# A change to a kernel

A Trainium2 kernel in raw Bass for eight cores. Each change is traced through the code before it is run; then its result is given, and at the end why.

## The inputs

From the reference program:

~~~python
kernel_name = 'mk_seq_preln_d1_jaxref_1024_5f565c'
def setup_inputs(seed: int = 0):
    np.random.seed(seed)
    _w = jnp.asarray
    def _L0_attn_setup():
        import jax, jax.numpy as jnp
        import numpy as np
        D_MODEL = 1024
        N_HEADS = 16
        DH = D_MODEL // N_HEADS
        B, T = (4, 2048)
        ROPE_BASE = 10000.0
        EPS = 1e-06
        def _rope(q, k, base=ROPE_BASE):
            half = q.shape[-1] // 2
            freqs = jnp.arange(half, dtype=q.dtype)
            inv_freq = base ** (-freqs / half)
            pos = jnp.arange(q.shape[2], dtype=q.dtype)
            ang = pos[:, None] * inv_freq[None, :]
            c = jnp.cos(ang)[None, None]
            s = jnp.sin(ang)[None, None]
            def rot(x):
                x1 = x[..., :half]
                x2 = x[..., half:2 * half]
                return jnp.concatenate([x1 * c - x2 * s, x1 * s + x2 * c], axis=-1)
            return (rot(q), rot(k))
        def _phi(x):
            return jax.nn.elu(x) + 1.0
        def _forward(x, Wq, Wk, Wv, Wo):
            Bx, Tx, D = x.shape
            H, dh = (N_HEADS, D // N_HEADS)
            q = (x @ Wq.T).reshape(Bx, Tx, H, dh).transpose(0, 2, 1, 3)
            k = (x @ Wk.T).reshape(Bx, Tx, H, dh).transpose(0, 2, 1, 3)
            v = (x @ Wv.T).reshape(Bx, Tx, H, dh).transpose(0, 2, 1, 3)
            q, k = _rope(q, k)
            q = _phi(q)
            k = _phi(k)
            qT = q.transpose(2, 0, 1, 3)
            kT = k.transpose(2, 0, 1, 3)
            vT = v.transpose(2, 0, 1, 3)
            def step(carry, qkv):
                K_sum, KV = carry
                q_t, k_t, v_t = qkv
                K_sum = K_sum + k_t
                KV = KV + k_t[..., :, None] * v_t[..., None, :]
                num = jnp.einsum('bhd,bhde->bhe', q_t, KV)
                den = jnp.maximum(jnp.einsum('bhd,bhd->bh', q_t, K_sum), EPS)
                return ((K_sum, KV), num / den[..., None])
            init = (jnp.zeros((Bx, H, dh), x.dtype), jnp.zeros((Bx, H, dh, dh), x.dtype))
            _, Y = jax.lax.scan(step, init, (qT, kT, vT))
            Y = Y.transpose(1, 0, 2, 3).reshape(Bx, Tx, D)
            return Y @ Wo.T
        key = jax.random.key(seed)
        kx, kq, kk, kv, ko = jax.random.split(key, 5)
        scale = 0.02
        return {'x': jax.random.normal(kx, (B, T, D_MODEL), jnp.float32), 'Wq': jax.random.normal(kq, (D_MODEL, D_MODEL), jnp.float32) * scale, 'Wk': jax.random.normal(kk, (D_MODEL, D_MODEL), jnp.float32) * scale, 'Wv': jax.random.normal(kv, (D_MODEL, D_MODEL), jnp.float32) * scale, 'Wo': jax.random.normal(ko, (D_MODEL, D_MODEL), jnp.float32) * scale}
    _L0_attn_in = _L0_attn_setup()
    def _L0_ffn_setup():
        import jax, jax.numpy as jnp
        import numpy as np
        key = jax.random.key(seed)
        kx, kw = jax.random.split(key)
        x = jax.random.normal(kx, (32, 4096, 1024), dtype=jnp.float32)
        weight = jax.random.normal(kw, (1024, 1024), dtype=jnp.float32) * 0.01
        return {'x': x, 'weight': weight}
    _L0_ffn_in = _L0_ffn_setup()
    _d = {
        "L0_attn_x": _L0_attn_in["x"],
        "L0_attn_Wq": _L0_attn_in["Wq"],
        "L0_attn_Wk": _L0_attn_in["Wk"],
        "L0_attn_Wv": _L0_attn_in["Wv"],
        "L0_attn_Wo": _L0_attn_in["Wo"],
        "L0_ffn_weight": _L0_ffn_in["weight"],
    }
    _x0 = _d["L0_attn_x"]
    _d["L0_attn_x"] = jax.random.normal(jax.random.fold_in(jax.random.key(seed), 1), (8, 4096, 1024), dtype=_x0.dtype)
    del _x0
    return _d
~~~

## The kernel

This version passes the check below. Parts that the changes do not touch are left out, as marked.

~~~python
import numpy as np
import ml_dtypes
import concourse.bass as bass
import concourse.mybir as mybir
from concourse.bass_utils import run_bass_kernel_spmd
from contextlib import ExitStack
F32 = mybir.dt.float32
BF16 = mybir.dt.bfloat16
AF = mybir.ActivationFunctionType
ALU = mybir.AluOpType
T_SEQ = 4096
D = 1024
H = 16
CH = 128
N = T_SEQ // CH
N_CORES = 8
EPS_LN = 1e-5
EPS_DEN = 1e-6
P0 = 3
I0 = 6
TE = 4
TF = 10
WS = 4
NX, NR = 4, 4
NV = 5
def bank_of(h):
    return 2 * (h // 8) + h % 2, h // 2 % 4
V_FIRST = {2: 0, 0: 1, 1: 2}
def qk_done(c, half=1):
    return 2 * c + half + 1
def v_rank(c):
    return V_FIRST.get(c, c)
def v_done(c, half=1):
    return qk_done(v_rank(c), half)
def v_T_done(n):
    return (n > 2) + (n > 3) + (n > 8)
def unit(c, part):
    return c + 4 * part if c < 4 else c + 4
Y_HEADS = [2 * a for a in range(7)] + [2 * a + 1 for a in range(7)] + [14, 15]
SLOT7 = 130
def has(c):
    return 0 <= c < N
def build_program():
    nc = bass.Bass("TRN2", target_bir_lowering=False)
    x_d = nc.dram_tensor("x", [T_SEQ, D], F32, kind="ExternalInput").ap()
    wq_d = nc.dram_tensor("wqT", [D, D], F32, kind="ExternalInput").ap()
    wk_d = nc.dram_tensor("wkT", [D, D], F32, kind="ExternalInput").ap()
    wv_d = nc.dram_tensor("wvT", [D, D], F32, kind="ExternalInput").ap()
    wo_d = nc.dram_tensor("woT", [D, D], F32, kind="ExternalInput").ap()
    wf_d = nc.dram_tensor("wfT", [D, D], F32, kind="ExternalInput").ap()
    tabC_d = nc.dram_tensor("tabC", [128, N * 32], BF16, kind="ExternalInput").ap()
    tabS_d = nc.dram_tensor("tabS", [128, N * 64], BF16, kind="ExternalInput").ap()
    mask_d = nc.dram_tensor("mask", [128, 128], BF16, kind="ExternalInput").ap()
    ident_d = nc.dram_tensor("ident", [128, 128], BF16, kind="ExternalInput").ap()
    out_d = nc.dram_tensor("out", [T_SEQ, D], F32, kind="ExternalOutput").ap()
    with ExitStack() as es:
        def sb(name, shape, dt=BF16):
            return es.enter_context(nc.sbuf_tensor(name, shape, dt))
        def ps(name, shape, dt=F32):
            return es.enter_context(nc.psum_tensor(name, shape, dt))
        def sem(name):
            return es.enter_context(nc.semaphore(name))
        wq, wk, wv, wo, wf = [sb(n, [128, 8 * D]) for n in ("wq", "wk", "wv", "wo", "wf")]
# ... lines 64 to 70 left out
        ln1T = [sb(f"lnAT{i}", [128, 8, 128]) for i in range(4)]
# ... lines 72 to 74 left out
        rot = sb("rot", [128, 2 * D])
        phi = [sb(f"phi{i}", [128, 2 * D]) for i in range(3)]
        qT = [sb(f"qT{i}", [128, 8, 128]) for i in range(3)]
        kT = [sb(f"kT{i}", [128, 8, 128]) for i in range(2)]
        vaug = [sb(f"vaug{i}", [128, H * 65]) for i in range(NV)]
        Asb = [sb(f"Asb{i}", [128, H * 128]) for i in range(2)]
        KVs = [sb(f"KVs{i}", [128, 9 * 65]) for i in range(2)]
        Ysb = [sb(f"Ysb{i}", [128, D]) for i in range(2)]
        YT = [sb(f"YT{i}", [128, 8, 128]) for i in range(4)]
# ... lines 84 to 92 left out
        R = ps("R", [128, 8 * 512])
# ... lines 94 to 99 left out
        s_last = sem("st_last")
        d_1T, d_2T, d_qT, d_kT, d_YT = [[sem(f"d_{n}{i}") for i in range(2)]
                                        for n in ("1T", "2T", "qT", "kT", "YT")]
        d_2L = [sem(f"d_2L{i}") for i in range(4)]
        p_T, p_q, p_k, p_v, p_wo, p_ff, p_A, p_Y, p_kv = [
            sem(f"p_{n}") for n in ("T", "q", "k", "v", "wo", "ff", "A", "Y", "kv")]
        a_T, a_sign, a_q, a_k, a_v, a_A, a_kvs, a_ex = [
            sem(f"a_{n}") for n in ("T", "sign", "q", "k", "v", "A", "kvs", "ex")]
        a_lnv, a_rstd, a_ln1, a_ln2 = [sem(f"a_{n}") for n in ("lnv", "rstd", "ln1", "ln2")]
        v_init, v_T, v_bn, v_aggr, v_nmr, v_den, v_y, v_clr, v_rope, v_phi, v_mask, v_res1, v_res2 = [
            sem(f"v_{n}") for n in ("init", "T", "bn", "aggr", "nmr", "den", "y", "clr", "rope",
                                    "phi", "mask", "res1", "res2")]
        block = es.enter_context(nc.Block())
        def slot(c):
            return 16 * (c // 2 + 1)
        def slot1(c):
            return 16 * ((c - 5) // 2 + 1)
        def slotq(c):
            return 16 * (c // 2)
        T_LN = {0: 0, 1: 1, 2: 2, 3: 3, 4: 8}
        T_Q = {0: 4, 1: 5}
        T_K = {0: 6, 1: 7}
        ITER = range(I0, N)
        WO_BANK = {N - 4: 4, N - 2: 4, N - 1: 2}
        FF_BANK = {N - 5: 0, N - 4: 0, N - 3: 4, N - 2: 6, N - 1: 2}
        def landed2(c):
            return (d_2L[c - N + 4], 16) if c >= N - 4 else (d_2T[c % 2], slot(c))
        def x_first(c):
            return xr[c] if c < NR else xs[c % NX]
        def x_buf(c):
            return xs[c % NX] if c >= N - NX else xr[c % NR]
        def ln2_buf(c):
            return ln1[c % 2] if c >= N - 4 else ln2
        def ln2T_buf(c):
            return ln1T[c % 4] if c >= N - 4 else ln2T[c % 2]
        def bank(b):
            return R[:, b * 512:(b + 1) * 512]
        kva, kvb = bank(6), bank(7)
        def y_cols(slot_of_y):
            o = (4, 5, 7)[slot_of_y // 7] * 512 + slot_of_y % 7 * 65
            return R[:, o:o + 65]
        @block.tensor
        def _(pe):
            def proj_half(b, lhs, w, half, done):
                for k in range(8):
                    m = pe.matmul(bank(b), lhs[:, k, :],
                                  w[:, k * D + half * 512:k * D + half * 512 + 512],
                                  start=(k == 0), stop=(k == 7))
                m.then_inc(done, 1)
# ... lines 149 to 159 left out
            def ln_transpose(c):
                pe.wait_ge(a_ln1, c + 1)
                transpose(T_LN[c], ln1[c % 2])
            def q_transpose(c):
                pe.wait_ge(v_phi, unit(c, 0) + 1)
                transpose(T_Q[c], phi[c % 3][:, 0:D])
            def k_transpose(c):
                pe.wait_ge(v_phi, unit(c, 1) + 1)
                transpose(T_K[c], phi[c % 3][:, D:2 * D])
# ... lines 169 to 186 left out
            def kv_slot(a, par):
                rows = slice(64 * par, 64 * par + 64)
                return kva[rows, a * 65:a * 65 + 65] if a < 7 else kvb[rows, SLOT7:SLOT7 + 65]
            def scores_ready(c):
                if c < 2:
                    pe.wait_ge(a_T, T_K[c] + 1)
                else:
                    pe.wait_ge(d_qT[c % 2], slotq(c))
                    pe.wait_ge(d_kT[c % 2], slotq(c))
            def scores(c):
                for g in range(2):
                    for j in range(4):
                        a = 4 * g + j
                        for par in range(2):
                            rows = slice(64 * par, 64 * par + 64)
                            m = pe.matmul(
                                R[:, (2 * g + par) * 512 + j * 128:
                                  (2 * g + par) * 512 + j * 128 + 128],
                                kT[c % 2][rows, a, :], qT[c % 3][rows, a, :],
                                start=True, stop=True, skip_group_check=True)
                    m.then_inc(p_A, 1)
# ... lines 208 to 214 left out
            def update_ready(c):
                if c > 0:
                    pe.wait_ge(a_kvs, 3 * c)
                    pe.wait_ge(v_clr, c)
                pe.wait_ge(v_phi, unit(c, 1) + 1)
            def update(c):
                va = vaug[c % NV]
                for a in range(8):
                    for par in range(2):
                        h = 2 * a + par
                        m = pe.matmul(kv_slot(a, par),
                                      phi[c % 3][:, D + h * 64:D + h * 64 + 64],
                                      va[:, h * 65:h * 65 + 65],
                                      start=False, stop=(c == N - 2), skip_group_check=True)
                m.then_inc(p_kv, 1)
            def from_state(c):
                KV = KVs[c % 2]
                for a in range(7):
                    for par in range(2):
                        rows = slice(64 * par, 64 * par + 64)
                        pe.matmul(y_cols(7 * par + a), qT[c % 3][rows, a, :],
                                  KV[rows, a * 65:a * 65 + 65],
                                  start=(a == 0), stop=False, skip_group_check=True)
                pe.matmul(kvb[:, 0:130], qT[c % 3][:, 7, :], KV[:, 455:585],
                          start=False, stop=False, skip_group_check=True)
            def from_chunk(c):
                va = vaug[c % NV]
                for n, h in enumerate(Y_HEADS):
                    b, j = bank_of(h)
                    m = pe.matmul(y_cols(n), Asb[c % 2][:, (4 * b + j) * 128:(4 * b + j) * 128 + 128],
                                  va[:, h * 65:h * 65 + 65],
                                  start=(c == 0 and n in (0, 7)), stop=(n in (6, 13)),
                                  skip_group_check=True)
                m.then_inc(p_Y, 1)
            def wo_proj(c, free=None, first=0):
                b = WO_BANK.get(c, 0)
                pe.wait_ge(d_YT[c % 2], slot(c))
                for half in range(2):
                    if free:
                        pe.wait_ge(free, first + half)
                    proj_half(b + half, YT[c % 4], wo, half, p_wo)
            def ffn(c, free=None, first=0):
                b = FF_BANK.get(c, 2)
                pe.wait_ge(*landed2(c))
                for half in range(2):
                    if free:
                        pe.wait_ge(free, first + half)
                    proj_half(b + half, ln2T_buf(c), wf, half, p_ff)
            def warm_up(n):
                for _ in range(n):
                    pe.matmul(bank(3), KVs[0][:, 0:128], KVs[0][:, 0:512],
                              start=True, stop=True, skip_group_check=True)
# ... lines 267 to 288 left out
            for a in (1, 2):
                first_slice(wk, "wk", a, (0, 1, 2), p_k)
            pe.wait_ge(a_q, qk_done(3))
            q_transpose(0)
            first_slice(wk, "wk", 3, (0, 1), p_k)
# ... lines 294 to 300 left out
            for a in (1, 2):
                first_slice(wv, "wv", a, (0, 1, 2), p_v)
            pe.wait_ge(a_k, qk_done(3))
            k_transpose(0)
            first_slice(wv, "wv", 3, (2, 0), p_v)
            k_transpose(1)
            first_slice(wv, "wv", 3, (1,), p_v)
            for half in range(2):
                pe.wait_ge(a_v, v_done(2, half))
                proj_half(4 + half, ln1T[3], wv, half, p_v)
            ln_transpose(4)
            scores_ready(0)
            pe.wait_ge(a_v, v_done(1))
            scores(0)
            pe.wait_ge(a_T, T_LN[4] + 1)
            pe.wait_ge(v_T, v_T_done(9))
            for half in range(2):
                pe.wait_ge(a_v, v_done(3, half))
                proj_half(4 + half, ln1T[0], wq, half, p_q)
            zero_state()
# ... lines 321 to 325 left out
            scores(1)
            pe.wait_ge(a_q, qk_done(4))
            pe.wait_ge(v_mask, 1)
            from_chunk(0)
            for half in range(2):
                pe.wait_ge(a_A, 4 + half + 1)
                proj_half(half, ln1T[0], wk, half, p_k)
            pe.wait_ge(v_y, 2 * (1))
            for half in range(2):
                proj_half(4 + half, ln1T[0], wv, half, p_v)
            update_ready(1)
            scores_ready(2)
            pe.wait_ge(a_A, 8)
            pe.wait_ge(a_k, qk_done(4))
            update(1)
            scores(2)
            pe.wait_ge(a_v, v_done(4))
            from_state(1)
            pe.wait_ge(v_mask, 2)
            from_chunk(1)
            pe.wait_ge(d_1T[1], slot1(5))
            for half in range(2):
                pe.wait_ge(a_A, 8 + half + 1)
                proj_half(half, ln1T[1], wq, half, p_q)
            for half in range(2):
                pe.wait_ge(a_A, 8 + half + 3)
                proj_half(2 + half, ln1T[1], wk, half, p_k)
            update_ready(2)
            scores_ready(3)
            pe.wait_ge(v_y, 2 * (2))
            pe.wait_ge(a_q, qk_done(5))
            update(2)
            pe.wait_ge(a_k, qk_done(5))
            scores(3)
            from_state(2)
            pe.wait_ge(v_mask, 3)
            from_chunk(2)
            for a in range(WS):
                pe.wait_ge(s_w["wo"][a], 16)
            wo_proj(0, a_A, 13)
            pe.wait_ge(v_y, 2 * (3))
            for half in range(2):
                proj_half(4 + half, ln1T[1], wv, half, p_v)
            update_ready(3)
            scores_ready(4)
            pe.wait_ge(a_A, 16)
            pe.wait_ge(v_res1, 2)
            update(3)
            scores(4)
            pe.wait_ge(a_v, v_done(5))
            from_state(3)
            pe.wait_ge(v_mask, 4)
            from_chunk(3)
            for i in ITER:
                qb, kb = (0, 2) if i == I0 else (4, 0)
                pe.wait_ge(d_1T[i % 2], slot1(i))
                for half in range(2):
                    if i == I0:
                        pe.wait_ge(a_A, 4 * (i - 2) + half + 1)
                    else:
                        pe.wait_ge(v_y, 2 * (i - 2))
                    proj_half(qb + half, ln1T[i % 4], wq, half, p_q)
                for half in range(2):
                    if i == I0:
                        pe.wait_ge(a_A, 4 * (i - 2) + half + 3)
                    else:
                        pe.wait_ge(v_res1, 2 * (i - 6) + half + 1)
                    proj_half(kb + half, ln1T[i % 4], wk, half, p_k)
                if i == I0:
                    pe.wait_ge(v_y, 2 * (i - 2))
                else:
                    pe.wait_ge(a_q, qk_done(i, 0))
                proj_half(4, ln1T[i % 4], wv, 0, p_v)
                pe.wait_ge(a_q, qk_done(i))
                update_ready(i - 2)
                scores_ready(i - 1)
                pe.wait_ge(v_mask, i - 1)
                pe.wait_ge(a_A, 4 * (i - 1))
                if i > I0 + 1:
                    pe.wait_ge(v_res2, 2 * (i - 7))
                proj_half(5, ln1T[i % 4], wv, 1, p_v)
                pe.wait_ge(a_k, qk_done(i))
                update(i - 2)
                scores(i - 1)
                pe.wait_ge(a_v, v_done(i))
                from_state(i - 2)
                from_chunk(i - 2)
                wo_proj(i - 5, a_A, 4 * (i - 1) + 1)
                if i == I0 + 1:
                    pe.wait_ge(a_sign, WS)
                if has(i - 7):
                    ffn(i - 7, a_A, 4 * (i - 1) + 3)
            wo_proj(N - 5, v_res1, 2 * (N - 6) + 1)
            ffn(N - 7, v_res2, 2 * (N - 8) + 1)
            pe.wait_ge(v_y, 2 * (N - 2))
            wo_proj(N - 4)
            update_ready(N - 2)
            scores_ready(N - 1)
            pe.wait_ge(v_mask, N - 1)
            pe.wait_ge(a_A, 4 * (N - 1))
            pe.wait_ge(v_res1, 2 * (N - 4))
            pe.wait_ge(v_res2, 2 * (N - 6))
            update(N - 2)
            scores(N - 1)
            pe.wait_ge(v_res1, 2 * (N - 3))
            from_state(N - 2)
            from_chunk(N - 2)
            wo_proj(N - 3, a_A, 4 * (N - 1) + 1)
            ffn(N - 6, a_A, 4 * (N - 1) + 3)
            pe.wait_ge(v_y, 2 * (N - 1))
            pe.wait_ge(a_kvs, 3 * (N - 1))
            pe.wait_ge(v_clr, N - 1)
# ... lines 438 to 440 left out
            ffn(N - 5, v_res1, 2 * (N - 3) + 1)
            pe.wait_ge(v_y, 2 * N)
            wo_proj(N - 2)
            wo_proj(N - 1, v_res2, 2 * (N - 6) + 1)
            ffn(N - 4, v_res2, 2 * (N - 5) + 1)
            ffn(N - 3, v_res1, 2 * (N - 2) + 1)
            ffn(N - 2)
            ffn(N - 1, v_res1, 2 * (N - 1) + 1)
        @block.vector
        def _(ve):
            n_bn = n_aggr = 0
            Ra = R[:, 4 * 512:6 * 512].rearrange("p (b w) -> p b w", w=512)
            Ra = Ra[:, :, 0:455].rearrange("p b (j e) -> p b j e", e=65)
            Rc = kvb[:, 0:130].rearrange("p (j e) -> p j e", e=65)
            def divide(c):
                ve.wait_ge(p_Y, c + 1)
                ve.tensor_scalar(out=den[:, 0:14].rearrange("p (b j) -> p b j", j=7),
                                 in0=Ra[:, :, :, 64], scalar1=EPS_DEN, scalar2=None,
                                 op0=ALU.max).then_inc(v_den, 1)
                ve.tensor_scalar(out=den[:, 14:16], in0=Rc[:, :, 64], scalar1=EPS_DEN,
                                 scalar2=None, op0=ALU.max).then_inc(v_den, 1)
                ve.wait_ge(v_den, 3 * c + 2)
                ve.reciprocal(rden[:], den[:]).then_inc(v_den, 1)
                ve.wait_ge(v_den, 3 * c + 3)
                if c > 1:
                    ve.wait_ge(d_YT[c % 2], slot(c - 2))
                ve.tensor_tensor(
                    out=Ysb[c % 2][:, 0:896].rearrange("p (b j e) -> p b j e", b=2, e=64),
                    in0=Ra[:, :, :, 0:64],
                    in1=rden[:, 0:14].rearrange("p (b j) -> p b j", j=7)
                    .unsqueeze(3).broadcast_to([128, 2, 7, 64]),
                    op=ALU.mult).then_inc(v_y, 1)
                ve.tensor_tensor(
                    out=Ysb[c % 2][:, 896:1024].rearrange("p (j e) -> p j e", e=64),
                    in0=Rc[:, :, 0:64],
                    in1=rden[:, 14:16].unsqueeze(2).broadcast_to([128, 2, 64]),
                    op=ALU.mult).then_inc(v_y, 1)
                if c < N - 1:
                    ve.wait_ge(v_y, 2 * c + 2)
                    ve.memset(kvb[:, 0:130], 0.0).then_inc(v_clr, 1)
# ... lines 481 to 518 left out
            def ln_stats(c1, c2):
                ln_moments(c1, c2)
                ln_bias(c1, c2)
            def cols_of(c, part):
                u = unit(c, part)
                if c < 4:
                    return slice(part * D, (part + 1) * D), slice(u % 2 * D, (u % 2 + 1) * D)
                return slice(0, 2 * D), slice(0, 2 * D)
            def rope_products(c, part=0):
# ... lines 528 to 540 left out
                if part == 0:
                    ve.wait_ge(a_q, qk_done(c))
                if part == 1 or c >= 4:
                    ve.wait_ge(a_k, qk_done(c))
                if c >= 4:
                    ve.wait_ge(v_phi, u)
# ... lines 547 to 560 left out
            def rope_parts(c, part=0):
                own, turned = cols_of(c, part)
                t, r, u = qk[c % 3][:, own], rot[:, turned], unit(c, part)
                ve.wait_ge(v_rope, 5 * u + 2)
                ve.tensor_tensor(out=r, in0=r, in1=t, op=ALU.add).then_inc(v_rope, 1)
                ve.wait_ge(v_rope, 5 * u + 3)
                ve.tensor_scalar(out=t, in0=r, scalar1=0.0, scalar2=None,
                                 op0=ALU.min).then_inc(v_rope, 1)
                ve.wait_ge(v_rope, 5 * u + 4)
                ve.tensor_scalar(out=r, in0=r, scalar1=0.0, scalar2=None,
                                 op0=ALU.max).then_inc(v_rope, 1)
            def rope(c):
                rope_products(c)
                rope_parts(c)
            def feature(c, part=0):
                own, turned = cols_of(c, part)
                u = unit(c, part)
                ve.wait_ge(a_ex, u + 1)
                ve.wait_ge(v_rope, 5 * u + 5)
                if c >= 5:
                    ve.wait_ge(p_kv, c - 2)
                    ve.wait_ge(d_qT[(c - 3) % 2], slotq(c - 3))
                    ve.wait_ge(d_kT[(c - 3) % 2], slotq(c - 3))
                elif c == 4 or (c == 3 and part == 1):
                    ve.wait_ge(p_kv, c - 2)
                    ve.wait_ge(p_T, 2 * (T_K[c - 3] + 1))
                elif c == 3:
                    ve.wait_ge(p_T, 2 * (T_Q[0] + 1))
                ve.tensor_tensor(out=phi[c % 3][:, own], in0=rot[:, turned],
                                 in1=qk[c % 3][:, own], op=ALU.add).then_inc(v_phi, 1)
            def causal(c):
                if c == 0:
                    ve.wait_ge(s_t["mask"], 16)
                ve.wait_ge(a_A, 4 * (c + 1))
                av = Asb[c % 2][:].rearrange("p (h t) -> p h t", t=128)
                ve.tensor_tensor(out=av, in0=av,
                                 in1=maskt[:].unsqueeze(1).broadcast_to([128, H, 128]),
                                 op=ALU.mult).then_inc(v_mask, 1)
            def t_evict(n, dst):
                ve.wait_ge(p_T, 2 * n + 2)
                src = kvb
                ve.tensor_copy(out=dst[:, 4:8, :],
                               in_=src.rearrange("p (k t) -> p k t", t=128)).then_inc(v_T, 1)
            ve.memset(KVs[0][:], 0.0)
            ve.memset(epsc[:], EPS_LN)
            ve.memset(mv[:], 1.0)
            ve.drain().then_inc(v_init, 1)
            for i in range(NV):
                ve.memset(vaug[i][:].rearrange("p (h e) -> p h e", e=65)[:, :, 64], 1.0)
            ve.memset(KVs[1][:], 0.0)
            ve.drain().then_inc(v_init, 1)
            def residual1(c):
                if NR <= c < N - NX:
                    ve.wait_ge(s_r[c % NR], 16 * (c // NR))
                for half in range(2):
                    cs = slice(half * 512, (half + 1) * 512)
                    ve.wait_ge(p_wo, 2 * c + half + 1)
                    ve.tensor_tensor(out=x_buf(c)[:, cs], in0=bank(WO_BANK.get(c, 0) + half),
                                     in1=x_buf(c)[:, cs], op=ALU.add).then_inc(v_res1, 1)
            def residual2(c):
                ve.wait_ge(a_ln2, c + 1)
                for half in range(2):
                    cs = slice(half * 512, (half + 1) * 512)
                    ve.wait_ge(p_ff, 2 * c + half + 1)
                    ve.tensor_tensor(out=x_buf(c)[:, cs], in0=bank(FF_BANK.get(c, 2) + half),
                                     in1=x_buf(c)[:, cs], op=ALU.add).then_inc(v_res2, 1)
            ln_stats(0, -1)
            ln_stats(1, -1)
# ... lines 629 to 668 left out
            causal(2)
            rope_products(5)
            ln_bias(6, -1)
            divide(2)
            rope_parts(5)
            residual1(0)
            causal(3)
            feature(5)
            divide(3)
            causal(4)
            for i in ITER:
                ln_stats(i + 1, i - 6)
                rope(i)
                divide(i - 2)
                causal(i - 1)
                residual1(i - 5)
                feature(i)
                if has(i - 7):
                    residual2(i - 7)
            ln_stats(N + 1, N - 6)
            residual1(N - 5)
            ln_stats(N + 2, N - 5)
            residual2(N - 7)
# ... lines 692 to 698 left out
            ln_stats(N + 4, N - 3)
            residual2(N - 5)
            residual1(N - 2)
            ln_stats(N + 5, N - 2)
            residual1(N - 1)
            ln_stats(N + 6, N - 1)
            for c in range(N - 4, N):
                residual2(c)
        @block.scalar
        def _(ac):
            n_aggr = 0
            def ln_rstd(c1, c2):
                nonlocal n_aggr
                step = c1
                n_aggr += has(c1) + has(c2)
                ac.wait_ge(v_aggr, n_aggr)
                if step > 0:
                    ac.wait_ge(v_nmr, step)
                ac.activation(lnv[:], mv[:].rearrange("p (l s) -> p l s", s=2)[:, :, 1],
                              AF.Ln, bias=epsc[:]).then_inc(a_lnv, 1)
                ac.wait_ge(a_lnv, step + 1)
                if has(c1 - 1):
                    ac.wait_ge(a_ln1, c1)
                if has(c2 - 1):
                    ac.wait_ge(a_ln2, c2)
                ac.activation(rstd[:], lnv[:], AF.Exp, scale=-0.5).then_inc(a_rstd, 1)
            def ln_first(c):
                ac.wait_ge(v_nmr, c + 1)
                if 2 <= c < 7:
                    ac.wait_ge(p_T, 2 * (T_LN[c - 2] + 1))
                elif c >= 7:
                    ac.wait_ge(d_1T[c % 2], slot1(c - 2))
                ac.activation(ln1[c % 2][:], x_first(c)[:], AF.Identity, bias=nmr[:, 0:1],
                              scale=rstd[:, 0:1]).then_inc(a_ln1, 1)
            def ln_second(c):
                ac.wait_ge(v_nmr, c + 8)
                if 0 < c < N - 4:
                    ac.wait_ge(*landed2(c - 1))
                elif c >= N - 2:
                    ac.wait_ge(*landed2(c - 2))
                elif c >= N - 4:
                    ac.wait_ge(d_1T[c % 2], slot1(c + 2))
                ac.activation(ln2_buf(c)[:], x_buf(c)[:], AF.Identity, bias=nmr[:, 1:2],
                              scale=rstd[:, 1:2]).then_inc(a_ln2, 1)
            def t_evict_all(n, dst):
                ac.wait_ge(p_T, 2 * n + 2)
                b = 4 if n == 1 else 6
                ac.copy(dst[:], R[:, b * 512:(b + 2) * 512]
                        .rearrange("p (k t) -> p k t", t=128)).then_inc(a_T, 1)
            def t_evict(n, dst):
                ac.wait_ge(p_T, 2 * n + 1)
                src = kva
                ac.copy(dst[:, 0:4, :],
                        src.rearrange("p (k t) -> p k t", t=128)).then_inc(a_T, 1)
            def evict_q(c, b):
                if has(c - 3):
                    ac.wait_ge(v_phi, unit(c - 3, 0) + 1)
                for half in range(2):
                    ac.wait_ge(p_q, 2 * c + half + 1)
                    ac.copy(qk[c % 3][:, half * 512:half * 512 + 512],
                            bank(b + half)).then_inc(a_q, 1)
            def evict_k(c, b):
                if has(c - 3):
                    ac.wait_ge(v_phi, unit(c - 3, 1) + 1)
                for half in range(2):
                    ac.wait_ge(p_k, 2 * c + half + 1)
                    ac.copy(qk[c % 3][:, D + half * 512:D + half * 512 + 512],
                            bank(b + half)).then_inc(a_k, 1)
            def evict_v(c, b):
                vv = vaug[c % NV][:].rearrange("p (h e) -> p h e", e=65)
                if has(c - NV):
                    ac.wait_ge(p_Y, c - NV + 1)
                for half in range(2):
                    ac.wait_ge(p_v, 2 * v_rank(c) + half + 1)
                    ac.copy(vv[:, half * 8:half * 8 + 8, 0:64],
                            bank(b + half).rearrange("p (h e) -> p h e",
                                                     e=64)).then_inc(a_v, 1)
            def exponent(c, part=0):
                u = unit(c, part)
                own = slice(part * D, (part + 1) * D) if c < 4 else slice(0, 2 * D)
                ac.wait_ge(v_rope, 5 * u + 4)
                ac.activation(qk[c % 3][:, own], qk[c % 3][:, own], AF.Exp).then_inc(a_ex, 1)
            def state(c):
                KV = KVs[c % 2]
                ac.wait_ge(p_kv, c)
                if has(c - 2):
                    ac.wait_ge(p_Y, c - 1)
                ac.copy(KV[:, 0:455], kva[:, 0:455]).then_inc(a_kvs, 1)
            def state_last(c):
                ac.wait_ge(v_clr, c)
                for par in range(2):
                    rows = slice(64 * par, 64 * par + 64)
                    ac.copy(KVs[c % 2][rows, 455 + 65 * par:520 + 65 * par],
                            kvb[rows, SLOT7:SLOT7 + 65]).then_inc(a_kvs, 1)
            def evict_A(c):
                if has(c - 2):
                    ac.wait_ge(p_Y, c - 1)
                for g in range(2):
                    ac.wait_ge(p_A, 2 * c + g + 1)
                    for b in (2 * g, 2 * g + 1):
                        ac.copy(Asb[c % 2][:, b * 512:(b + 1) * 512], bank(b)).then_inc(a_A, 1)
            def sign(a):
                ac.wait_ge(s_w["wf"][a], 16)
                cols = slice(a * 2 * D, (a + 1) * 2 * D)
                ac.sign(wf[:, cols], wf[:, cols]).then_inc(a_sign, 1)
# ... lines 804 to 826 left out
            evict_k(1, 2)
            exponent(3, 0)
            evict_k(2, 4)
            exponent(0, 1)
            exponent(1, 1)
            evict_k(3, 6)
            ln_rstd(4, -1)
            t_evict_all(6, kT[0])
            evict_v(2, 4)
            ln_first(4)
            t_evict_all(7, kT[1])
            evict_v(0, 0)
            evict_v(1, 2)
            evict_v(3, 4)
            t_evict(8, ln1T[0])
            exponent(2, 1)
            ln_rstd(5, -1)
            evict_A(0)
            evict_q(4, 4)
            ln_first(5)
            evict_A(1)
            exponent(3, 1)
            state(1)
            evict_k(4, 0)
            state_last(1)
            evict_v(4, 4)
            evict_A(2)
            exponent(4)
            state(2)
            evict_q(5, 0)
            state_last(2)
            evict_k(5, 2)
            ln_rstd(6, -1)
            evict_A(3)
            state(3)
            ln_first(6)
            state_last(3)
            exponent(5)
            evict_v(5, 4)
            evict_A(4)
            state(4)
            sign(0)
            sign(1)
            state_last(4)
            for i in ITER:
# ... lines 872 to 902 left out
        def _(gp):
            def load_w(dst, src, name, a):
                gp.dma_start(out=dst[:, a * 2 * D:(a + 1) * 2 * D].rearrange("p (k o) -> p k o", k=2),
                             in_=src[a * 256:(a + 1) * 256, :]
                             .rearrange("(k p) o -> p k o", p=128)).then_inc(s_w[name][a], 16)
            def load_x(c):
                if c >= NR + NX:
                    gp.wait_ge(a_ln1, c - NX + 1)
                gp.dma_start(out=xs[c % NX][:],
                             in_=x_d[c * 128:(c + 1) * 128, :]).then_inc(s_x[c % NX], 16)
            def load_second(c):
                gp.dma_start(out=xr[c][:],
                             in_=x_d[c * 128:(c + 1) * 128, :]).then_inc(s_x0[c], 16)
            def load_r(c):
                gp.wait_ge(s_out[c % NR], 16 * (c // NR))
                gp.dma_start(out=xr[c % NR][:],
                             in_=x_d[c * 128:(c + 1) * 128, :]).then_inc(s_r[c % NR], 16)
            def store(c):
                gp.wait_ge(v_res2, 2 * (c + 1))
                gp.dma_start(out=out_d[c * 128:(c + 1) * 128, :],
                             in_=x_buf(c)[:]).then_inc(s_out[c % NR], 16)
            for a in range(WS):
                load_w(wq, wq_d, "wq", a)
                if a == 2:
                    load_second(3)
            for a in range(WS):
                load_w(wk, wk_d, "wk", a)
            for a in range(WS - 1):
                load_w(wv, wv_d, "wv", a)
            load_x(4)
            load_w(wv, wv_d, "wv", 3)
            load_x(5)
            for a in range(WS):
                load_w(wo, wo_d, "wo", a)
            load_x(6)
            for a in range(2):
                load_w(wf, wf_d, "wf", a)
            gp.wait_ge(d_kT[1], slotq(3))
            load_w(wf, wf_d, "wf", 2)
            load_x(7)
            gp.wait_ge(d_kT[0], slotq(4))
            load_w(wf, wf_d, "wf", 3)
            load_x(8)
            for i in range(I0, N + 4):
                if i < N:
                    gp.wait_ge(d_kT[(i - 1) % 2], slotq(i - 1))
                if has(i - 8):
                    store(i - 8)
                if has(i + 3):
                    load_x(i + 3)
                if NR <= i - 4 < N - NX:
                    load_r(i - 4)
            for j in range(NR):
                gp.wait_ge(s_out[j], 16 * (N // NR - 1))
        @block.sync
        def _(sy):
            def transpose_q(c):
                sy.wait_ge(v_phi, unit(c, 0) + 1)
                if c == 3:
                    sy.wait_ge(p_A, 2)
                elif has(c - 3):
                    sy.wait_ge(p_Y, c - 2)
                sy.dma_start_transpose(qT[c % 3][:], phi[c % 3][:, 0:D]).then_inc(d_qT[c % 2], 16)
            def transpose_k(c):
                sy.wait_ge(v_phi, unit(c, 1) + 1)
                sy.wait_ge(p_A, 2 * (c - 1))
                sy.dma_start_transpose(kT[c % 2][:],
                                       phi[c % 3][:, D:2 * D]).then_inc(d_kT[c % 2], 16)
            def transpose_qk(c):
                transpose_q(c)
                transpose_k(c)
            def transpose_y(c):
                sy.wait_ge(v_y, 2 * (c + 1))
                if has(c - 4):
                    sy.wait_ge(p_wo, 2 * (c - 3))
                sy.dma_start_transpose(YT[c % 4][:], Ysb[c % 2][:]).then_inc(d_YT[c % 2], 16)
            def load_first(c):
                sy.dma_start(out=xr[c][:],
                             in_=x_d[c * 128:(c + 1) * 128, :]).then_inc(s_x0[c], 16)
# ... lines 982 to 988 left out
            def transpose_ln1(c):
                sy.wait_ge(a_ln1, c + 1)
                sy.wait_ge(p_v, max(2 * P0, 2 * (c - 3)))
                sy.dma_start_transpose(ln1T[c % 4][:], ln1[c % 2][:]).then_inc(d_1T[c % 2], 16)
            def transpose_ln2(c):
                sy.wait_ge(a_ln2, c + 1)
                if has(c - 2) and c < N - 4:
                    sy.wait_ge(p_ff, 2 * (c - 1))
                elif c >= N - 4:
                    sy.wait_ge(p_v, 2 * (c + 1))
                sy.dma_start_transpose(ln2T_buf(c)[:], ln2_buf(c)[:]).then_inc(landed2(c)[0], 16)
            def load_tables(a, b, n):
                sy.dma_start(out=tabC[:, a * 32:b * 32],
                             in_=tabC_d[:, a * 32:b * 32]).then_inc(s_t["tabC" + n], 16)
                sy.dma_start(out=tabS[:, a * 64:b * 64],
                             in_=tabS_d[:, a * 64:b * 64]).then_inc(s_t["tabS" + n], 16)
            transpose_q(2)
            sy.wait_ge(v_phi, unit(0, 1) + 1)
            load_tables(TE, TF, "1")
            transpose_k(2)
# ... lines 1009 to 1018 left out
            for i in ITER:
                if has(i + 1):
                    transpose_ln1(i + 1)
                if i == N - 1:
                    transpose_ln2(i - 6)
                    transpose_y(i - 2)
                else:
                    transpose_y(i - 2)
                    transpose_ln2(i - 6)
                transpose_qk(i)
                if i == I0 + 1:
                    load_tables(TF, N, "2")
            transpose_ln2(N - 6)
            transpose_ln2(N - 5)
            transpose_y(N - 2)
            transpose_ln2(N - 4)
            transpose_y(N - 1)
            for c in (N - 3, N - 2, N - 1):
                transpose_ln2(c)
            for c in range(N - NR, N - 1):
                sy.wait_ge(v_res2, 2 * (c + 1))
                sy.dma_start(out=out_d[c * 128:(c + 1) * 128, :],
                             in_=x_buf(c)[:]).then_inc(s_last, 16)
            for half in range(2):
                cs = slice(half * 512, (half + 1) * 512)
                sy.wait_ge(v_res2, 2 * (N - 1) + half + 1)
                sy.dma_start(out=out_d[(N - 1) * 128:N * 128, cs],
                             in_=x_buf(N - 1)[:, cs]).then_inc(s_last, 16)
            sy.wait_ge(s_last, 16 * (NR + 1))
    return nc
def _host_tables():
    inv = 10000.0 ** (-np.arange(32, dtype=np.float64) / 32.0)
    ang = np.arange(T_SEQ, dtype=np.float64)[:, None] * inv[None, :]
    C, S = np.cos(ang), np.sin(ang)
    SS = np.concatenate([-S, S], axis=1)
    C = C.reshape(N, 128, 32).transpose(1, 0, 2).reshape(128, N * 32)
    SS = SS.reshape(N, 128, 64).transpose(1, 0, 2).reshape(128, N * 64)
    mask = (np.arange(128)[:, None] <= np.arange(128)[None, :]).astype(np.float64)
    bf = ml_dtypes.bfloat16
    return C.astype(bf), SS.astype(bf), mask.astype(bf), np.eye(128).astype(bf)
# ... lines 1059 to 1069 left out
    for core in range(N_CORES):
# ... lines 1071 to 1079 left out
~~~

## The check

Each version is built for the chip and then run in the instruction-level simulator with its race detector on. The run must end, and the outputs must be finite and agree with the reference within bounds. A version can fail by a data race, a semaphore race, a deadlock, NaN or inf, wrong values, a read of memory that it has not written, or a refusal by the build. The simulator fills memory that was never written with NaN and refuses most reads of bytes that still belong to an earlier tile.

## Change 1, to the kernel above

~~~diff
--- before.py
+++ after.py
@@ -36,7 +36,8 @@
     return (n > 2) + (n > 3) + (n > 8)
 def unit(c, part):
     return c + 4 * part if c < 4 else c + 4
-Y_HEADS = [2 * a for a in range(7)] + [2 * a + 1 for a in range(7)] + [14, 15]
+Y_HEADS = [1, 0, 2, 4, 6, 8, 10, 3, 5, 7, 9, 11, 13, 12, 14, 15]
+STATE_PAIRS = [(14, 1), (0, 3), (2, 5), (4, 7), (6, 9), (8, 11), (10, 13), (12, 15)]
 SLOT7 = 130
 def has(c):
     return 0 <= c < N
@@ -120,6 +121,7 @@
         T_Q = {0: 4, 1: 5}
         T_K = {0: 6, 1: 7}
         ITER = range(I0, N)
+        LAST_COLS = [slice(0, 512), slice(512, 768), slice(768, 1024)]
         WO_BANK = {N - 4: 4, N - 2: 4, N - 1: 2}
         FF_BANK = {N - 5: 0, N - 4: 0, N - 3: 4, N - 2: 6, N - 1: 2}
         def landed2(c):
@@ -227,16 +229,19 @@
                                       va[:, h * 65:h * 65 + 65],
                                       start=False, stop=(c == N - 2), skip_group_check=True)
                 m.then_inc(p_kv, 1)
-            def from_state(c):
+            def from_state(c, free=None, count=0):
                 KV = KVs[c % 2]
-                for a in range(7):
-                    for par in range(2):
+                for n, pair in enumerate(STATE_PAIRS):
+                    if free and n == 1:
+                        pe.wait_ge(free, count)
+                    for h in pair:
+                        a, par = h // 2, h % 2
                         rows = slice(64 * par, 64 * par + 64)
-                        pe.matmul(y_cols(7 * par + a), qT[c % 3][rows, a, :],
-                                  KV[rows, a * 65:a * 65 + 65],
-                                  start=(a == 0), stop=False, skip_group_check=True)
-                pe.matmul(kvb[:, 0:130], qT[c % 3][:, 7, :], KV[:, 455:585],
-                          start=False, stop=False, skip_group_check=True)
+                        cols = a * 65 if a < 7 else 455 + 65 * par
+                        y = Y_HEADS.index(h)
+                        out = y_cols(y) if a < 7 else kvb[:, 65 * par:65 * par + 65]
+                        pe.matmul(out, qT[c % 3][rows, a, :], KV[rows, cols:cols + 65],
+                                  start=(y in (0, 7)), stop=False, skip_group_check=True)
             def from_chunk(c):
                 va = vaug[c % NV]
                 for n, h in enumerate(Y_HEADS):
@@ -308,7 +313,8 @@
             for half in range(2):
                 pe.wait_ge(a_v, v_done(2, half))
                 proj_half(4 + half, ln1T[3], wv, half, p_v)
-            ln_transpose(4)
+                if half == 0:
+                    ln_transpose(4)
             scores_ready(0)
             pe.wait_ge(a_v, v_done(1))
             scores(0)
@@ -337,10 +343,10 @@
             scores_ready(2)
             pe.wait_ge(a_A, 8)
             pe.wait_ge(a_k, qk_done(4))
+            pe.wait_ge(a_v, v_done(4, 0))
             update(1)
             scores(2)
-            pe.wait_ge(a_v, v_done(4))
-            from_state(1)
+            from_state(1, a_v, v_done(4))
             pe.wait_ge(v_mask, 2)
             from_chunk(1)
             pe.wait_ge(d_1T[1], slot1(5))
@@ -350,13 +356,15 @@
             for half in range(2):
                 pe.wait_ge(a_A, 8 + half + 3)
                 proj_half(2 + half, ln1T[1], wk, half, p_k)
+            pe.wait_ge(v_y, 2 * (2))
+            proj_half(4, ln1T[1], wv, 0, p_v)
             update_ready(2)
             scores_ready(3)
-            pe.wait_ge(v_y, 2 * (2))
             pe.wait_ge(a_q, qk_done(5))
+            pe.wait_ge(a_k, qk_done(5))
             update(2)
-            pe.wait_ge(a_k, qk_done(5))
             scores(3)
+            pe.wait_ge(a_v, v_done(5, 0))
             from_state(2)
             pe.wait_ge(v_mask, 3)
             from_chunk(2)
@@ -364,16 +372,15 @@
                 pe.wait_ge(s_w["wo"][a], 16)
             wo_proj(0, a_A, 13)
             pe.wait_ge(v_y, 2 * (3))
-            for half in range(2):
-                proj_half(4 + half, ln1T[1], wv, half, p_v)
+            proj_half(5, ln1T[1], wv, 1, p_v)
             update_ready(3)
             scores_ready(4)
             pe.wait_ge(a_A, 16)
             pe.wait_ge(v_res1, 2)
+            pe.wait_ge(a_v, v_done(5, 0))
             update(3)
             scores(4)
-            pe.wait_ge(a_v, v_done(5))
-            from_state(3)
+            from_state(3, a_v, v_done(5))
             pe.wait_ge(v_mask, 4)
             from_chunk(3)
             for i in ITER:
@@ -405,10 +412,10 @@
                     pe.wait_ge(v_res2, 2 * (i - 7))
                 proj_half(5, ln1T[i % 4], wv, 1, p_v)
                 pe.wait_ge(a_k, qk_done(i))
+                pe.wait_ge(a_v, v_done(i, 0))
                 update(i - 2)
                 scores(i - 1)
-                pe.wait_ge(a_v, v_done(i))
-                from_state(i - 2)
+                from_state(i - 2, a_v, v_done(i))
                 from_chunk(i - 2)
                 wo_proj(i - 5, a_A, 4 * (i - 1) + 1)
                 if i == I0 + 1:
@@ -427,8 +434,8 @@
             pe.wait_ge(v_res2, 2 * (N - 6))
             update(N - 2)
             scores(N - 1)
-            pe.wait_ge(v_res1, 2 * (N - 3))
-            from_state(N - 2)
+            pe.wait_ge(v_res1, 2 * (N - 4) + 1)
+            from_state(N - 2, v_res1, 2 * (N - 3))
             from_chunk(N - 2)
             wo_proj(N - 3, a_A, 4 * (N - 1) + 1)
             ffn(N - 6, a_A, 4 * (N - 1) + 3)
@@ -445,7 +452,16 @@
             ffn(N - 4, v_res2, 2 * (N - 5) + 1)
             ffn(N - 3, v_res1, 2 * (N - 2) + 1)
             ffn(N - 2)
-            ffn(N - 1, v_res1, 2 * (N - 1) + 1)
+            pe.wait_ge(*landed2(N - 1))
+            pe.wait_ge(v_res1, 2 * (N - 1) + 1)
+            proj_half(2, ln2T_buf(N - 1), wf, 0, p_ff)
+            pe.wait_ge(v_res1, 2 * N)
+            for cs in LAST_COLS[1:]:
+                for k in range(8):
+                    m = pe.matmul(bank(3)[:, cs.start - 512:cs.stop - 512], ln2T_buf(N - 1)[:, k, :],
+                                  wf[:, k * D + cs.start:k * D + cs.stop],
+                                  start=(k == 0), stop=(k == 7), skip_group_check=True)
+                m.then_inc(p_ff, 1)
         @block.vector
         def _(ve):
             n_bn = n_aggr = 0
@@ -566,6 +582,11 @@
                 ve.wait_ge(v_rope, 5 * u + 3)
                 ve.tensor_scalar(out=t, in0=r, scalar1=0.0, scalar2=None,
                                  op0=ALU.min).then_inc(v_rope, 1)
+                if c < 5 or c > I0:
+                    rope_positive(c, part)
+            def rope_positive(c, part=0):
+                own, turned = cols_of(c, part)
+                r, u = rot[:, turned], unit(c, part)
                 ve.wait_ge(v_rope, 5 * u + 4)
                 ve.tensor_scalar(out=r, in0=r, scalar1=0.0, scalar2=None,
                                  op0=ALU.max).then_inc(v_rope, 1)
@@ -607,7 +628,6 @@
             ve.drain().then_inc(v_init, 1)
             for i in range(NV):
                 ve.memset(vaug[i][:].rearrange("p (h e) -> p h e", e=65)[:, :, 64], 1.0)
-            ve.memset(KVs[1][:], 0.0)
             ve.drain().then_inc(v_init, 1)
             def residual1(c):
                 if NR <= c < N - NX:
@@ -672,6 +692,7 @@
             divide(2)
             rope_parts(5)
             residual1(0)
+            rope_positive(5)
             causal(3)
             feature(5)
             divide(3)
@@ -680,9 +701,15 @@
                 ln_stats(i + 1, i - 6)
                 rope(i)
                 divide(i - 2)
-                causal(i - 1)
-                residual1(i - 5)
-                feature(i)
+                if i > I0:
+                    causal(i - 1)
+                    residual1(i - 5)
+                    feature(i)
+                else:
+                    rope_positive(i)
+                    feature(i)
+                    residual1(i - 5)
+                    causal(i - 1)
                 if has(i - 7):
                     residual2(i - 7)
             ln_stats(N + 1, N - 6)
@@ -702,8 +729,14 @@
             ln_stats(N + 5, N - 2)
             residual1(N - 1)
             ln_stats(N + 6, N - 1)
-            for c in range(N - 4, N):
+            for c in range(N - 4, N - 1):
                 residual2(c)
+            ve.wait_ge(a_ln2, N)
+            for n, cs in enumerate(LAST_COLS):
+                ve.wait_ge(p_ff, 2 * (N - 1) + n + 1)
+                ve.tensor_tensor(out=x_buf(N - 1)[:, cs],
+                                 in0=R[:, 2 * 512 + cs.start:2 * 512 + cs.stop],
+                                 in1=x_buf(N - 1)[:, cs], op=ALU.add).then_inc(v_res2, 1)
         @block.scalar
         def _(ac):
             n_aggr = 0
@@ -757,18 +790,18 @@
                     ac.wait_ge(p_q, 2 * c + half + 1)
                     ac.copy(qk[c % 3][:, half * 512:half * 512 + 512],
                             bank(b + half)).then_inc(a_q, 1)
-            def evict_k(c, b):
+            def evict_k(c, b, halves=(0, 1)):
                 if has(c - 3):
                     ac.wait_ge(v_phi, unit(c - 3, 1) + 1)
-                for half in range(2):
+                for half in halves:
                     ac.wait_ge(p_k, 2 * c + half + 1)
                     ac.copy(qk[c % 3][:, D + half * 512:D + half * 512 + 512],
                             bank(b + half)).then_inc(a_k, 1)
-            def evict_v(c, b):
+            def evict_v(c, b, halves=(0, 1)):
                 vv = vaug[c % NV][:].rearrange("p (h e) -> p h e", e=65)
                 if has(c - NV):
                     ac.wait_ge(p_Y, c - NV + 1)
-                for half in range(2):
+                for half in halves:
                     ac.wait_ge(p_v, 2 * v_rank(c) + half + 1)
                     ac.copy(vv[:, half * 8:half * 8 + 8, 0:64],
                             bank(b + half).rearrange("p (h e) -> p h e",
@@ -830,22 +863,22 @@
             exponent(0, 1)
             exponent(1, 1)
             evict_k(3, 6)
+            t_evict_all(6, kT[0])
             ln_rstd(4, -1)
-            t_evict_all(6, kT[0])
             evict_v(2, 4)
             ln_first(4)
             t_evict_all(7, kT[1])
             evict_v(0, 0)
             evict_v(1, 2)
+            t_evict(8, ln1T[0])
             evict_v(3, 4)
-            t_evict(8, ln1T[0])
             exponent(2, 1)
             ln_rstd(5, -1)
             evict_A(0)
             evict_q(4, 4)
-            ln_first(5)
             evict_A(1)
             exponent(3, 1)
+            ln_first(5)
             state(1)
             evict_k(4, 0)
             state_last(1)
@@ -855,14 +888,16 @@
             state(2)
             evict_q(5, 0)
             state_last(2)
-            evict_k(5, 2)
+            evict_k(5, 2, (0,))
             ln_rstd(6, -1)
+            evict_k(5, 2, (1,))
+            evict_v(5, 4, (0,))
             evict_A(3)
             state(3)
             ln_first(6)
             state_last(3)
             exponent(5)
-            evict_v(5, 4)
+            evict_v(5, 4, (1,))
             evict_A(4)
             state(4)
             sign(0)
@@ -934,15 +969,17 @@
             load_x(5)
             for a in range(WS):
                 load_w(wo, wo_d, "wo", a)
+            gp.wait_ge(d_qT[1], slotq(3))
             load_x(6)
-            for a in range(2):
-                load_w(wf, wf_d, "wf", a)
+            load_w(wf, wf_d, "wf", 0)
             gp.wait_ge(d_kT[1], slotq(3))
-            load_w(wf, wf_d, "wf", 2)
+            load_w(wf, wf_d, "wf", 1)
             load_x(7)
             gp.wait_ge(d_kT[0], slotq(4))
+            load_w(wf, wf_d, "wf", 2)
+            load_x(8)
+            gp.wait_ge(d_kT[1], slotq(5))
             load_w(wf, wf_d, "wf", 3)
-            load_x(8)
             for i in range(I0, N + 4):
                 if i < N:
                     gp.wait_ge(d_kT[(i - 1) % 2], slotq(i - 1))
@@ -1022,10 +1059,14 @@
                 if i == N - 1:
                     transpose_ln2(i - 6)
                     transpose_y(i - 2)
+                elif i > I0:
+                    transpose_y(i - 2)
+                    transpose_ln2(i - 6)
                 else:
                     transpose_y(i - 2)
+                transpose_qk(i)
+                if i == I0:
                     transpose_ln2(i - 6)
-                transpose_qk(i)
                 if i == I0 + 1:
                     load_tables(TF, N, "2")
             transpose_ln2(N - 6)
@@ -1039,12 +1080,11 @@
                 sy.wait_ge(v_res2, 2 * (c + 1))
                 sy.dma_start(out=out_d[c * 128:(c + 1) * 128, :],
                              in_=x_buf(c)[:]).then_inc(s_last, 16)
-            for half in range(2):
-                cs = slice(half * 512, (half + 1) * 512)
-                sy.wait_ge(v_res2, 2 * (N - 1) + half + 1)
+            for n, cs in enumerate(LAST_COLS):
+                sy.wait_ge(v_res2, 2 * (N - 1) + n + 1)
                 sy.dma_start(out=out_d[(N - 1) * 128:N * 128, cs],
                              in_=x_buf(N - 1)[:, cs]).then_inc(s_last, 16)
-            sy.wait_ge(s_last, 16 * (NR + 1))
+            sy.wait_ge(s_last, 16 * (NR + 2))
     return nc
 def _host_tables():
     inv = 10000.0 ** (-np.arange(32, dtype=np.float64) / 32.0)
~~~

### Trace

1. The hunks in order.
 - `Y_HEADS` is reordered and `STATE_PAIRS` is new.
 - `LAST_COLS` cuts 1024 columns into 512, 256, 256.
 - `from_state` goes per head, with an optional wait before pair 1 (banks 4, 5, 7, `KVs`, `qT`).
 - `ln_transpose(4)` moves between the two V halves of chunk 3.
 - In `from_state(1)`, `(3)` and ITER, the `a_v` wait splits in two. The V halves of chunk 5 split around chunk 2's work.
 - The tail `from_state(N - 2)` gets split `v_res1` waits.
 - `ffn(N - 1)` becomes one half in bank 2 and two slices in bank 3, three `p_ff` increments.
 - `rope_positive` is split out for c = 5, 6.
 - The memset of `KVs[1]` goes.
 - DVE order changes at I0. The last residual has three parts.
 - Scalar evictions are reordered, with `halves` arguments.
 - GpSimd load waits change (`d_qT[1]`, `d_kT`).
 - Sync order at I0 changes, and the last store has three parts.

2. Head placement. `Y_HEADS.index` gives heads 1,0,2,4,6,8,10 slots 0..6 (bank 4); 3,5,7,9,11,13,12 slots 7..13 (bank 5); 14,15 slots 14,15 (bank 7). All 16 heads occur once. `from_chunk` enumerates the same list, so its columns match. `start=(y in (0, 7))`: head 1 is the first in bank 4 (pair 0) and head 3 the first in bank 5 (pair 1), so no later `start` clears a begun sum. The `Ysb` order follows the list. The host's ordering of `woT` is left out.

3. Bank freedom for pair 0. Heads 14 and 1 write banks 7 and 4. In ITER `pe.wait_ge(a_v, v_done(i, 0))` is 2i+1, so bank 4's V half is evicted; bank 5 waits for 2i+2 before pair 1. Bank 7 columns 0:130 are cleared under `update_ready`'s `v_clr`. At the tail, `v_res1` 2(N-4)+1 = 57 covers bank 4 and 58 covers bank 5 for the residual of N-4. These close.

4. Row tiles inside `from_state`. Odd heads use rows 64:128 and even heads rows 0:64. The old code kept parity 0 in bank 4, parity 1 in bank 5, and 14/15 in one full-height matmul. The new sequence is 14(b7), 1(b4, rows 64), 0(b4, rows 0), 3(b5), ..., 10(b4), 13(b5, rows 64), 12(b5, rows 0), 15(b7). Can 13 and 12 overlap? Nothing stands between them, and the outputs cover all four quadrants. The Trainium skill's PSUM page says two TensorE writes from different row tiles of one tiling mode into one bank × quadrant collide; queue order does not prevent it, since such row tiles run concurrently. This is open: a bank conflict on the chip, though whether the check sees it is uncertain. For 1 and 0 the optional `a_v` wait says nothing about head 1's completion, and `from_state(2)` has no such wait at all.

5. Removed memset. Does anything read unwritten `KVs[1]` bytes? `state` writes 0:455 on all rows; `state_last` writes rows 0:64 at 455:520 and rows 64:128 at 520:585. The new reads are `KV[rows, cols:cols + 65]` with `cols = 455 + 65*par`, exactly those blocks. `warm_up` uses `KVs[0]`, still set.

6. V halves of chunk 5. PE: `v_y` 4, then half 0 to bank 4 (`p_v` 11), update(2), scores(3), wait `a_v` 11, from_state(2). Scalar: evict_k half 0, `ln_rstd(6)`, evict_k half 1, evict_v half 0 waiting `p_v` 11, then evict_A(3). The PE reaches `p_v` 11 without evict_A(3). `evict_v`'s `p_Y` >= 1 is old by then. Does `ln_rstd(6)` ahead of evict_k half 1 form a cycle with `rope_products(5)`? It needs chunk 6's aggregate, whose `ln_moments` call is in left-out lines; `ln_bias(6, -1)` is a separate call, so the printed text shows no cycle. Half 1 goes to bank 5 after `v_y` 6, and `v_done(5)` = 12 guards pair 1 of from_state(3).

7. I0 order. DVE at i = 6: rope without the max, divide(4), `rope_positive(6)`, feature(6), residual1(1), causal(5). `v_rope` still counts five per unit, and exponent waits 5u+4, before the max. feature(6) needs `p_kv` 4, reached by update(4), which precedes divide(4)'s `p_Y` 5. residual1(1) needs wo_proj(1), waiting on `a_A` only. Sync's later transpose_ln2(0) feeds ffn(0) at i = 7. No cycle in these.

8. GpSimd. `d_qT[1]` at slotq(3) = 16 comes from q(3); q(5) is issued only after `p_Y` 3, which follows `scores_ready(3)`, so the wait is met by one increment set. `d_kT[1]` 32 is k(5). Only `wf` parts 0 and 1 are needed by the printed signs before ITER, and part 1 waits on k(3), well earlier. x(6) now depends on q(3); its relation to the left-out DVE lines cannot be settled.

9. The last FFN. PE: `proj_half(2, ...)` gives `p_ff` 63. Slice 512:768 writes bank 3 columns 0:256, giving 64. Slice 768:1024 writes bank 3 columns 256:512, giving 65. DVE: `ve.wait_ge(p_ff, 2 * (N - 1) + n + 1)` gives 63, 64, 65. For n = 1 the `in0` is `R[:, 1536:1792]`, bank 3, once `p_ff` is 64. Does anything hold the PE's second slice back until that read ends? Between slices the loop holds only matmuls and `m.then_inc(p_ff, 1)`; the waits on `v_res1` come before both slices. So the PE starts eight matmuls into bank 3 as DVE is released to read bank 3, all 128 partitions.

10. Timing of that pair. DVE's part 0 reads 512 fp32 from PSUM at about one element per cycle, (512+151)/0.96 = 690 ns. Slice 1 takes about eight times 256/2.4 + 2.5, near 870 ns. DVE is therefore idle when 64 arrives and starts its 256-column read while slice 2, another 870 ns, runs. The columns are disjoint, but the PSUM page says a different address in the same bank × quadrant still collides. The old `ffn(N - 1)` increment came only after the whole bank was written.

11. The `s_last` total: three whole chunks plus three slices make six, 16*(NR+2) = 96, matching. Bounds of the three stores are right.

12. Weighing. The state reads, counts and reordered evictions close where printed. Two bank sharings stay open: adjacent row tiles in `from_state` (13 then 12), met first in execution but dependent on modelled array concurrency, and DVE reading bank 3 against the PE's last slice, two engines with no ordering and near-certain overlap. Both are the same class, and the second is the firmer ground. The forecast is a PSUM bank conflict reported as a race.

Verdict before the run: it fails with a data race (chance of passing: 12 in 100).

### Result

The version failed with a data race.

~~~text
PsumBankConflict: PSUM bank conflict (core 0): PE WRITE(R) and the earlier PE WRITE(R) both use PSUM bank 4, partitions 0-31, and nothing orders them: the earlier instruction is PE instruction #438 and engine PE is only synchronized with PE instructions through #404. PSUM collision: two Tensor Engine matmuls from different row tiles (stationary operands at SBUF partitions 64 and 0, tiling mode 64x128) write the same PSUM bank quadrant (partitions 0-127 and 0-127) without ordering. The PE array runs different row tiles of one tiling mode concurrently; on trn2 this is NRT error 1004 (PSUM_COLLISION) at 4 or more fp32 columns per matmul and silently wrong sums at 1-2 columns.
Prior Instruction I-579 :  PE Matmult out=[dt.float32@R_set+2048:[[4096, 128], [1, 65]]] in=[dt.bfloat16@KVs1_set+37440:[[585, 64], [1, 65]], dt.bfloat16@qT1_set+65536:[[1024, 64], [1, 128]]] start_tensor_calc=True stop_tensor_calc=False tile_size=(64, 128) tile_position=(64, 0) 
Current Instruction I-581 :  PE Matmult out=[dt.float32@R_set+2113:[[4096, 128], [1, 65]]] in=[dt.bfloat16@KVs1_set:[[585, 64], [1, 65]], dt.bfloat16@qT1_set:[[1024, 64], [1, 128]]] start_tensor_calc=False stop_tensor_calc=False tile_size=(64, 128) tile_position=(0, 0) 
~~~

## Trying a fix

Step 4 found it: I-579 (head 1, row 64) and I-581 (head 0, row 0) share bank 4. Heads 12/13 and 14/15 repeat it. Each bank needs one row tile: old `Y_HEADS`, full-height 14/15, zeroed `KVs[1]`. Step 9's bank-3 overlap needs another bank.

~~~diff
--- before.py
+++ after.py
@@ -37,6 +37,5 @@
 def unit(c, part):
     return c + 4 * part if c < 4 else c + 4
-Y_HEADS = [1, 0, 2, 4, 6, 8, 10, 3, 5, 7, 9, 11, 13, 12, 14, 15]
-STATE_PAIRS = [(14, 1), (0, 3), (2, 5), (4, 7), (6, 9), (8, 11), (10, 13), (12, 15)]
+Y_HEADS = [2 * a for a in range(7)] + [2 * a + 1 for a in range(7)] + [14, 15]
 SLOT7 = 130
 def has(c):
@@ -123,4 +122,5 @@
         ITER = range(I0, N)
         LAST_COLS = [slice(0, 512), slice(512, 768), slice(768, 1024)]
+        LAST_AT = [2 * 512, 3 * 512, 0]
         WO_BANK = {N - 4: 4, N - 2: 4, N - 1: 2}
         FF_BANK = {N - 5: 0, N - 4: 0, N - 3: 4, N - 2: 6, N - 1: 2}
@@ -232,15 +232,14 @@
             def from_state(c, free=None, count=0):
                 KV = KVs[c % 2]
-                for n, pair in enumerate(STATE_PAIRS):
-                    if free and n == 1:
+                pe.matmul(kvb[:, 0:130], qT[c % 3][:, 7, :], KV[:, 455:585],
+                          start=False, stop=False, skip_group_check=True)
+                for h in range(14):
+                    if free and h == 1:
                         pe.wait_ge(free, count)
-                    for h in pair:
-                        a, par = h // 2, h % 2
-                        rows = slice(64 * par, 64 * par + 64)
-                        cols = a * 65 if a < 7 else 455 + 65 * par
-                        y = Y_HEADS.index(h)
-                        out = y_cols(y) if a < 7 else kvb[:, 65 * par:65 * par + 65]
-                        pe.matmul(out, qT[c % 3][rows, a, :], KV[rows, cols:cols + 65],
-                                  start=(y in (0, 7)), stop=False, skip_group_check=True)
+                    a, par = h // 2, h % 2
+                    rows = slice(64 * par, 64 * par + 64)
+                    pe.matmul(y_cols(7 * par + a), qT[c % 3][rows, a, :],
+                              KV[rows, a * 65:a * 65 + 65],
+                              start=(a == 0), stop=False, skip_group_check=True)
             def from_chunk(c):
                 va = vaug[c % NV]
@@ -457,7 +456,9 @@
             proj_half(2, ln2T_buf(N - 1), wf, 0, p_ff)
             pe.wait_ge(v_res1, 2 * N)
-            for cs in LAST_COLS[1:]:
+            for cs, at in zip(LAST_COLS[1:], LAST_AT[1:]):
+                if at == 0:
+                    pe.wait_ge(v_res2, 2 * (N - 4) + 1)
                 for k in range(8):
-                    m = pe.matmul(bank(3)[:, cs.start - 512:cs.stop - 512], ln2T_buf(N - 1)[:, k, :],
+                    m = pe.matmul(R[:, at:at + 256], ln2T_buf(N - 1)[:, k, :],
                                   wf[:, k * D + cs.start:k * D + cs.stop],
                                   start=(k == 0), stop=(k == 7), skip_group_check=True)
@@ -629,4 +630,5 @@
             for i in range(NV):
                 ve.memset(vaug[i][:].rearrange("p (h e) -> p h e", e=65)[:, :, 64], 1.0)
+            ve.memset(KVs[1][:], 0.0)
             ve.drain().then_inc(v_init, 1)
             def residual1(c):
@@ -736,5 +738,5 @@
                 ve.wait_ge(p_ff, 2 * (N - 1) + n + 1)
                 ve.tensor_tensor(out=x_buf(N - 1)[:, cs],
-                                 in0=R[:, 2 * 512 + cs.start:2 * 512 + cs.stop],
+                                 in0=R[:, LAST_AT[n]:LAST_AT[n] + cs.stop - cs.start],
                                  in1=x_buf(N - 1)[:, cs], op=ALU.add).then_inc(v_res2, 1)
         @block.scalar
~~~

Even heads now use bank 4 and odd heads bank 5, one row tile each; 14/15 share one full-height matmul in bank 7, which may precede the wait. Bank 0 holds the last slice after `v_res2` 57, which residual2(28) supplies without needing that slice. The remaining risk is a race or deadlock in the reordered start-up, where left-out lines decide. Chance of passing: 80 in 100.

The patched version passed the check.

The patched version passes, and the row-tile fault is cured; no chip ran it. Head 0 and the full-height 14/15 matmul are ahead of the optional wait, and the three-part FFN is kept. The new head placement, half-height 14/15 products and dropped `KVs[1]` memset are given up. Neither the move to bank 0 nor its wait for `v_res2` 57 was tested alone, so the bank 3 overlap remains unproven by a run.

## Why change 1 failed

The change made head 1 (rows 64:128) and head 0 (rows 0:64) write bank 4 with nothing that orders the second after the first's completion. By the Trainium skill's PSUM page, two TensorE writes from different row tiles of one tiling mode into one bank quadrant collide, and software has to order them. Queue order does not do so, since such row tiles run concurrently. The passing kernel kept parity 0 in bank 4 and parity 1 in bank 5, and computed heads 14 and 15 with one full-height matmul. A chip is harmed as well: error 1004 at 4 or more columns, and here there are 65.

The trace in hindsight. The forecast was right about a bank conflict reported as a race. Step 4 reached the cause, though it led with heads 13 and 12, while the run stopped at 1 and 0. Step 12 called the bank 3 sharing "the firmer ground", which the run did not reach.

Step 7 is false: "`p_kv` 4, reached by update(4)". Counting from update(0), update(3) gives 4 and update(4) gives 5. The same step says that `wo_proj(1)` waits "on `a_A` only", but `wo_proj` first waits on `d_YT[c % 2]` as well.

The first result settles the doubt whether the check sees row-tile overlap. The bank 3 overlap of steps 9 and 10 was never run past the first fault. The patched version does not have it, since its last slice goes to bank 0 after `v_res2` 57, the end of DVE's read of that bank. Step 2 (host order of `woT`), step 6 (`ln_moments`) and step 8 (DVE lines) touched left-out lines.

To carry over. When matmuls that contract over only part of the 128 partitions are regrouped across PSUM banks, list each one's stationary start partition beside its bank. Two different row tiles of one tiling mode in one bank quadrant need real ordering that covers the earlier matmul's completion, which program order or a wait on older work does not give.
